# A change to a kernel

A Trainium2 kernel in raw Bass. Each change is traced through the code before it is run; then its result is given, and at the end why.

## The kernel

This version passes the check below. Parts that the changes do not touch are left out, as marked.

~~~python
from contextlib import ExitStack
import numpy as np
import concourse.bass as bass
from concourse import mybir
F32 = mybir.dt.float32
F32R = mybir.dt.float32r
BF16 = mybir.dt.bfloat16
ALU = mybir.AluOpType
ACT = mybir.ActivationFunctionType
AX_X = mybir.AxisListType.X
P = 128
UNITS = 16
T = 256
TT = T // P
D = 256
KD = D // P
H, HD = 16, 16
GT = P // H
# ... lines 19 to 27 left out
SLOT_FULL = 16 * (UNITS // 2)
class Unit:
    def __init__(self, pair, offset, least):
        self.pair, self.offset = pair, offset
        self.index = 2 * pair + offset
        self.slot = offset % 2
        self.turn = pair + offset // 2
        self.least = least
    def has(self, back):
        return self.least >= back
    def before(self, back):
        return Unit(self.pair, self.offset - back, self.least - back)
def nth(u, per_unit, k, loops=0):
    return u.index * per_unit + (k + loops * UNITS * per_unit)
def landed(u, dmas=1, loops=0):
    return u.turn * (16 * dmas) + 16 * dmas + loops * SLOT_FULL * dmas
def over_units(eng, units, stages):
    last = max(lag for lag, _ in stages)
    deepest = 4 if last <= 2 else 6
    assert last + 2 <= deepest and units % 2 == 0
    def step(t, pair=None):
        for lag, emit in stages:
            if pair is not None:
                emit(Unit(pair, t - lag, deepest - lag))
            elif 0 <= t - lag < units:
                emit(Unit(0, t - lag, t - lag))
    for t in range(deepest):
        step(t)
    with eng.Fori(deepest // 2, units // 2) as pair:
        for t in range(2):
            step(t, pair)
    for t in range(units, units + last):
        step(t)
def decoder(nc, x, ctx_512, Wq, Wk, Wv, lam, g1, g2, g3, W1, W2,
            xWq, xbq, xWk, xbk, xWv, xbv, wi, bi, wo, bo, lora_A, lora_B, gate_w, gate_b, out):
    assert x.shape == (UNITS, T, D)
    with ExitStack() as ctx:
        names = set()
        def sb(name, shape, dt=F32, where=ctx):
            return where.enter_context(nc.sbuf_tensor(name, shape, dt))
        def sem(name):
            assert name not in names
            names.add(name)
            return ctx.enter_context(nc.semaphore(name))
        bank = [ctx.enter_context(nc.psum_tensor(f"bank{i}", [P, 512], F32)) for i in range(8)]
        def pair(name, shape, where=ctx):
            return [sb(name + "_hi", shape, F32R, where), sb(name + "_lo", shape, F32R, where)]
# ... lines 75 to 86 left out
        g1c = sb("g1c", [P, KD])
# ... lines 88 to 96 left out
        slotmask = sb("slotmask", [P, GT])
        tril = sb("tril", [P, EX, EX])
        mhalf = sb("mhalf", [P, GROUPS])
        qkv_d = nc.dram_tensor("qkv_scratch", (3, UNITS, T, D), F32).ap()
        w_d = nc.dram_tensor("attn_scratch", (UNITS, T, D), F32).ap()
        x1_d = nc.dram_tensor("x1_scratch", (UNITS, T, D), F32).ap()
        x2_d = nc.dram_tensor("x2_scratch", (UNITS, T, D), F32).ap()
# ... lines 104 to 109 stand in the diff
            for key in ("k", "v", "w1", "w2", "xq"):
# ... lines 111 to 130 left out
        s_w = {k: sem("w_" + k) for k in ("early", "late", "small")}
# ... lines 132 to 136 left out
        s_wlo = sem("weight_lo")
# ... lines 138 to 144 left out
        s_foldlo = sem("fold_lo")
        ln_in = [sem(f"ln_in{i}") for i in range(2)]
        ln_stats, ln_var, ln_ved, ln_rstd = sem("ln_stats"), sem("ln_var"), sem("ln_var_eps"), sem("ln_rstd")
        ln_norm, ln_turned, ln_hi, ln_lo = sem("ln_norm"), sem("ln_turned"), sem("ln_hi"), sem("ln_lo")
# ... lines 149 to 154 stand in the diff
            a_ve = sb("a_ve", [P, 2, TT], F32, a)
            a_rs = sb("a_rs", [P, 2, TT], F32, a)
            a_xn = sb("a_xn", [P, 2, TT, D], F32, a)
            a_xT = [pair(f"a_xT{i}", [P, KD, T], a) for i in range(2)]
# ... lines 159 to 163 left out
        with ExitStack() as a:
# ... lines 165 to 173 left out
            h_qd = sb("h_qd", [P, 2, 3, GT, 512], BF16, a)
            h_kd = sb("h_kd", [P, 2, 3, GT, 512], BF16, a)
# ... lines 176 to 180 left out
        h_kdd = [sem(f"h_kdd{i}") for i in range(2)]
# ... lines 182 to 187 stand in the diff
            m_ss = sb("m_ss", [P, TT * H], F32, a)
# ... lines 189 to 195 left out
            m_t3 = sb("m_t3", [P, TT, D], F32, a)
# ... lines 197 to 203 stand in the diff
        m_xin = [sem(f"m_xin{i}") for i in range(2)]
# ... lines 205 to 207 left out
        m_turned, m_hi, m_lo = sem("m_turned"), sem("m_hi"), sem("m_lo")
# ... lines 209 to 214 stand in the diff
            c_mv = sb("c_mv", [P, 2, TT, 2], F32, a)
# ... lines 216 to 221 left out
            c_xT = [pair(f"c_xT{i}", [P, KD, T], a) for i in range(2)]
            c_ch = [pair(f"c_ch{i}", [P, TT, C], a) for i in range(2)]
            c_cT = [pair(f"c_cT{i}", [P, T], a) for i in range(2)]
            c_uT = [pair(f"c_uT{i}", [P, T], a) for i in range(2)]
# ... lines 226 to 231 left out
            c_pT = pair("c_pT", [P, TT, T], a)
            c_oT = pair("c_oT", [P, T], a)
# ... lines 234 to 241 left out
        c_o, c_ohi, c_olo = sem("c_o"), sem("c_ohi"), sem("c_olo")
# ... lines 243 to 255 stand in the diff
            f_mx = sb("f_mx", [P, TT], F32, a)
# ... lines 257 to 267 left out
            f_vs2 = sb("f_vs2", [P, TT], F32, a)
# ... lines 269 to 280 stand in the diff
        f_xbd = sem("f_xbd")
# ... lines 282 to 286 left out
        jobs = []
        for k in range(KD):
            jobs.append((blocks("q", (0, 1), k) + blocks("k", (0, 1), k), wqkvT, (k, 0, 512), k))
        for k in range(KD):
            jobs.append((blocks("v", (0, 1), k), wqkvT, (k, 512, 768), k))
        for key, dst in (("w1", w1T), ("w2", w2T)):
            jobs.append((blocks(key, (0, 1), 0) + blocks(key, (0, 1), 1), dst, None, None))
        EARLY = len(jobs)
        for k in range(KD):
            for half in range(2):
                jobs.append((blocks("wi", range(4 * half, 4 * half + 4), k), wiT, (k, 512 * half, 512 * half + 512), None))
        for j in range(0, FT, 2):
            jobs.append((blocks("wo", (0, 1), j) + blocks("wo", (0, 1), j + 1), woT, ("rows", j), None))
# ... lines 300 to 304 left out
        def target(part, at):
            if at is None:
                return part[:, :, :].rearrange("p a b -> p (a b)")
            if at[0] == "rows":
                return part[:, at[1]:at[1] + 2, :].rearrange("p a b -> p (a b)")
            if at[0] == "flat":
                return part[:, at[1]:at[1] + 512]
            return part[:, at[0], at[1]:at[2]]
# ... lines 313 to 315 left out
        def apart(eng):
            eng.sem_inc(s_passed, 1)
# ... lines 318 to 322 left out
            return ap.rearrange("p (e g) -> p e g", e=HD)
# ... lines 324 to 329 stand in the diff
            for dst, src in loads:
                sp.dma_start(dst if len(dst.shape) < 3 else dst[:, :, :], src).then_inc(s_w["early"], 16)
            small = [(g1c[:, :], g1.rearrange("(k p) -> p k", p=P)),
                     (lamt[:, :], lam.rearrange("(a n) -> a n", a=1).broadcast_to([P, 4])),
                     (g3row[:, :], g3.rearrange("(a n) -> a n", a=1).broadcast_to([P, D])),
                     (bvrow[:, :], xbv.rearrange("(a n) -> a n", a=1).broadcast_to([P, D])),
                     (gbrow[:, :], gate_b.rearrange("(a n) -> a n", a=1).broadcast_to([P, EX])),
                     (g2raw[:, 0, :], g2.rearrange("(a n) -> a n", a=1).broadcast_to([P, HD])),
                     (bic[:, :], bi.rearrange("(k p) -> p k", p=P)),
                     (bqc[:, :], xbq.rearrange("(k p) -> p k", p=P)),
# ... lines 340 to 345 stand in the diff
                    (nat["la"][:, 0, :], lora_A.rearrange("e r d -> (e r) d")),
                    (nat["gw"][0:EX, 0, :], gate_w)]
            late += [(nat["lb"][:, :, e, :], lora_B[e].rearrange("(m p) r -> p m r", p=P)) for e in range(EX)]
# ... lines 349 to 376 stand in the diff
            def load_q(u):
                if u.has(2):
                    sp.wait_ge(h_part["q"][3], nth(u, 1, -1))
                apart(sp)
                sp.dma_start(h_q[:, u.slot].rearrange("p (g e) -> p g e", e=HD), regroup(u, 0)).then_inc(h_qin[u.slot], 16)
            def store_w(u):
                sp.wait_ge(h_wd, nth(u, 1, 1))
                apart(sp)
                sp.dma_start(w_d[u.index].rearrange("(g t) (h e) -> t h g e", t=GT, e=HD),
                             h_w[:, :].rearrange("p (g e) -> p g e", e=HD)).then_inc(stored[u.slot], 16)
            def spread_k(u):
                sp.wait_ge(h_part["k"][3], nth(u, 1, 1))
                if u.has(2):
                    apart(sp)
                    sp.wait_ge(h_kv, nth(u, 1, -1))
                apart(sp)
# ... lines 393 to 407 stand in the diff
                apart(sp)
                sp.dma_start(m_x[:, u.slot], x_t[u.index]).then_inc(m_xin[u.slot], 16)
            def store_x1(u):
# ... lines 411 to 426 stand in the diff
                    apart(sp)
                    sp.wait_ge(c_cturned, nth(u, 1, -1))
                apart(sp)
                sp.dma_start(c_c[:, u.slot], ctx_t[u.index]).then_inc(c_cin[u.slot], 16)
            def store_x2(u):
# ... lines 432 to 453 stand in the diff
            for n, (a, b) in enumerate(((1, 0), (0, 1), (0, 0))):
# ... lines 455 to 458 left out
        def _(pe):
            pe.wait_ge(s_const, 1)
            pe.wait_ge(s_w["early"], 16 * N_EARLY)
            for n, (blks, _, _, _) in enumerate(jobs):
                if n == EARLY:
                    pe.wait_ge(s_w["late"], 16 * N_LATE)
# ... lines 465 to 490 left out
            pe.wait_ge(s_stage, len(jobs))
# ... lines 492 to 497 left out
            def turn_x(u):
                pe.wait_ge(ln_norm, nth(u, 1, 1, 0))
# ... lines 500 to 502 left out
            def project(u):
                pe.wait_ge(ln_lo, nth(u, 1, 1, 0))
                pe.wait_ge(s_wlo, len(jobs))
# ... lines 506 to 525 left out
            pe.wait_ge(a_elud, 2 * UNITS)
            pe.wait_ge(a_vcopy, UNITS)
# ... lines 528 to 536 left out
            def heads_kv(u):
                pe.wait_ge(h_kdd[u.slot], landed(u, GT))
# ... lines 539 to 541 left out
                grouped(bank[u.slot], h_kd[:, u.slot], h_vp[:, u.slot]).then_inc(h_kv, 1)
# ... lines 543 to 549 left out
            pe.wait_ge(h_wd, UNITS)
# ... lines 551 to 555 left out
            def hidden(u):
                pe.wait_ge(m_lo, nth(u, 1, 1))
                if u.has(2):
                    pe.wait_ge(m_gelu, nth(u, 1, -1))
# ... lines 560 to 565 left out
            def mixed(u):
                pe.wait_ge(m_glo, nth(u, 1, 1))
# ... lines 568 to 576 left out
            pe.wait_ge(m_yd, UNITS)
            def turn_context(u):
                pe.wait_ge(c_cin[u.slot], landed(u))
# ... lines 580 to 584 left out
            def turn_cx(u):
                pe.wait_ge(ln_norm, nth(u, 1, 1, 1))
# ... lines 587 to 631 left out
            pe.wait_ge(c_yd, 2 * UNITS)
            def turn_f(u):
                pe.wait_ge(ln_norm, nth(u, 1, 1, 2))
                if u.has(1):
                    pe.wait_ge(ln_lo, nth(u, 1, 0, 2))
                turn(bank[0], f_xn[:, u.slot]).then_inc(ln_turned, 1)
# ... lines 638 to 695 left out
            def fed(j):
                def emit(u):
                    pe.wait_ge(f_hlo, nth(u, 4, j + 1))
                    if j == 0 and u.has(1):
                        pe.wait_ge(f_yd, nth(u, 2, 0))
                    for i in range(TT):
                        for f in (2 * j, 2 * j + 1):
                            ins = product(pe, bank[3][:, i * D:(i + 1) * D],
                                          lambda p: f_hT[u.slot][p][:, f, i * P:(i + 1) * P],
                                          lambda p: woT[p][:, f, :], i == 0 and f == 0, f == FT - 1, True)
                    if j == 3:
                        ins.then_inc(f_o, 1)
# ... lines 708 to 711 left out
        def _(act):
            act.wait_ge(s_w["small"], 16 * N_SMALL)
            for n, (blks, _, _, k) in enumerate(jobs):
                width = len(blks) * P
                act.wait_ge(s_turn, n + 1)
                if n >= 2:
                    act.wait_ge(s_wlo, n - 1)
# ... lines 719 to 727 left out
            act.activation(wbkrow[:, :], bank[7][:, 0:D], ACT.Copy).then_inc(s_folde, 1)
# ... lines 729 to 736 stand in the diff
                    act.wait_ge(a_v, nth(u, 1, -1))
                act.activation(flat(a_xT[u.slot][0][:, :, :]), bank[4 * u.slot][:, :], ACT.Copy).then_inc(ln_hi, 1)
            def a_exps(i):
                def emit(u):
                    b = bank[4 * u.slot + 1 + i]
                    act.wait_ge(a_qk, nth(u, 2, i + 1))
                    if u.has(1):
                        act.wait_ge(a_elud, nth(u, 2, i - 1))
                    act.activation(a_exp[:, i], b[:, :], ACT.Relu, scale=-1.0).then_inc(a_negd, 1)
                    act.wait_ge(a_negd, nth(u, 2, i + 1))
                    act.activation(a_exp[:, i], a_exp[:, i], ACT.Exp, scale=-1.0).then_inc(a_expd, 1)
                return emit
            def a_values(u):
                act.wait_ge(a_v, nth(u, 1, 1))
                if u.has(2):
                    act.wait_ge(a_stored[u.slot], u.turn * 48)
                act.activation(a_out[:, u.slot, :, 2 * D:3 * D],
# ... lines 754 to 761 stand in the diff
                act.wait_ge(h_part[key][1], nth(u, 1, 1))
                act.activation(dst[:, 1], h_r[:, r], ACT.Copy).then_inc(h_part[key][2], 1)
            def kv_parts(u):
                act.wait_ge(h_kin[u.slot], landed(u))
                if u.has(1):
                    act.wait_ge(h_kdd[u.before(1).slot], landed(u.before(1), GT))
                part1("k", in_e(h_kp[:, 0]), by_e(h_k[:, u.slot]))
            def kv_rest(u):
                act.wait_ge(h_vin[u.slot], landed(u))
                if u.has(2):
                    act.wait_ge(h_kv, nth(u, 1, -1))
# ... lines 773 to 775 left out
            def q_parts(u):
                act.wait_ge(h_qin[u.slot], landed(u))
# ... lines 778 to 782 left out
            def m_parts(u):
                act.wait_ge(h_kv, nth(u, 1, 1))
# ... lines 785 to 788 left out
            def w_copy(u):
                act.wait_ge(h_out, nth(u, 1, 1))
                if u.has(1):
# ... lines 792 to 799 stand in the diff
# ... lines 800 to 808 left out
            def m_split(u):
# ... lines 810 to 812 left out
# ... lines 813 to 824 stand in the diff
# ... lines 825 to 844 left out
            def c_osplit(u):
                act.wait_ge(c_o, nth(u, 1, 1))
                if u.has(1):
# ... lines 848 to 855 stand in the diff
                    act.wait_ge(f_base, nth(u, 4, -4))
                act.activation(flat(f_xT[u.slot][0][:, :, :]), bank[0][:, :], ACT.Copy).then_inc(ln_hi, 1)
# ... lines 858 to 891 left out
        def _(dve):
# ... lines 893 to 895 left out
            dve.wait_ge(s_w["small"], 16 * N_SMALL)
# ... lines 897 to 903 left out
            for n, (blks, dst, at, k) in enumerate(jobs):
# ... lines 905 to 907 left out
                if n % 2:
                    dve.wait_ge(s_whi, n + 1)
                    dve.wait_ge(s_wlo, n)
                    dve.tensor_tensor(target(dst[1], at), stage[:, n % 2, 0:width],
                                      target(dst[0], at).bitcast(F32), ALU.subtract).then_inc(s_wlo, 1)
            dve.wait_ge(s_lamexp, 1)
            dve.tensor_tensor(ldiff[:, :], lexp[:, 1:2], lexp[:, 0:1], ALU.subtract).then_inc(s_lam, 1)
            dve.wait_ge(s_lam, 2)
            dve.tensor_scalar(qfac[:, :], ldiff[:, :], LAMBDA_INIT, HEAD_SCALE, ALU.subtract, ALU.mult).then_inc(s_foldlo, 1)
            dve.wait_ge(s_folde, 5)
# ... lines 918 to 925 stand in the diff
# ... lines 926 to 928 left out
                apart(dve)
# ... lines 930 to 932 left out
            def normalise(u, loops, src, mv, rs, dst):
                dve.wait_ge(ln_rstd, nth(u, 1, 1, loops))
                for i in range(TT):
                    ins = dve.tensor_scalar(dst[:, u.slot, i, :], src[:, u.slot, i, :], mv[:, u.slot, i, 0:1],
                                            rs[:, u.slot, i:i + 1], ALU.subtract, ALU.mult)
                ins.then_inc(ln_norm, 1)
            def low(u, hi_done, hi, lo, src, done, loops=0):
                dve.wait_ge(hi_done, nth(u, 1, 1, loops))
                dve.tensor_tensor(lo, src, hi.bitcast(F32), ALU.subtract).then_inc(done, 1)
            def a_moments(u):
                moments(u, 0, xin, a_st, a_mv)
            def a_normalise(u):
                if u.has(2):
                    dve.wait_ge(ln_turned, nth(u, 1, -1, 0))
                normalise(u, 0, xin, a_mv, a_rs, a_xn)
# ... lines 948 to 950 left out
            def a_elus(i):
                def emit(u):
                    dve.wait_ge(a_expd, nth(u, 2, i + 1))
                    if u.has(1):
                        dve.wait_ge(a_fin, nth(u, 6, 3 * i - 3))
                    dve.scalar_tensor_tensor(out=a_elu[:, i], in0=bank[4 * u.slot + 1 + i][:, :], scalar=0.0,
# ... lines 957 to 964 stand in the diff
                    dve.wait_ge(h_part[key][3], nth(u, 1, 0))
                dve.tensor_tensor(h_r[:, r], src, dst[:, 0], ALU.subtract).then_inc(h_part[key][1], 1)
            def part3(u, key, dst, r):
                dve.wait_ge(h_part[key][2], nth(u, 1, 1))
                dve.tensor_tensor(dst[:, 2], h_r[:, r], dst[:, 1], ALU.subtract).then_inc(h_part[key][3], 1)
# ... lines 970 to 973 left out
            def m_rest(u):
                dve.wait_ge(h_kv, nth(u, 1, 1))
# ... lines 976 to 978 left out
            def spread_q(part):
                def emit(u):
# ... lines 981 to 986 stand in the diff
                    ins.then_inc(h_qdd, 1)
# ... lines 988 to 995 stand in the diff
# ... lines 996 to 998 left out
            def m_heads(u):
                dve.wait_ge(m_rhd, nth(u, 1, 1))
                wide = m_rh[:, u.slot].rearrange("p (n o) -> p n o", o=1).broadcast_to([P, TT * H, HD])
# ... lines 1002 to 1021 left out
            def m_with_x(u):
                dve.wait_ge(m_xin[u.slot], landed(u))
# ... lines 1024 to 1029 left out
            def m_gsplit(u):
                dve.wait_ge(m_gelu, nth(u, 1, 1))
# ... lines 1032 to 1040 stand in the diff
                if u.has(2):
                    dve.wait_ge(stored[u.slot], u.turn * 16 + 1 * SLOT_FULL)
# ... lines 1043 to 1050 stand in the diff
                if u.has(2):
# ... lines 1052 to 1061 left out
            def c_usplit(u):
# ... lines 1063 to 1067 left out
                dve.scalar_tensor_tensor(out=c_uT[u.slot][1][:, :], in0=bank[2][:, 0:T], scalar=bqk[:, 0:1],
                                         in1=c_uT[u.slot][0][:, :].bitcast(F32), op0=ALU.add,
                                         op1=ALU.subtract).then_inc(c_ulo, 1)
            def c_max(u):
# ... lines 1072 to 1080 left out
                dve.scalar_tensor_tensor(out=c_nb[:, :], in0=c_r[:, u.slot], scalar=bqbk[:, 0:1], in1=c_mr[:, :],
                                         op0=ALU.add, op1=ALU.subtract).then_inc(c_nbd, 1)
# ... lines 1083 to 1090 left out
            def c_residual(u):
# ... lines 1092 to 1094 left out
                if u.has(2):
                    dve.wait_ge(stored[u.slot], u.turn * 16 + 2 * SLOT_FULL)
                for i in range(TT):
                    dve.scalar_tensor_tensor(out=c_y[:, u.slot, i], in0=bank[6 + u.slot][:, i * D:(i + 1) * D],
                                             scalar=c_inv[:, i:i + 1], in1=c_xb[:, u.slot, i],
# ... lines 1100 to 1107 stand in the diff
                if u.has(2):
                    dve.wait_ge(ln_turned, nth(u, 1, -1, 2))
                normalise(u, 2, f_x, f_mv, f_rs, f_xn)
            def f_low(u):
                low(u, ln_hi, flat(f_xT[u.slot][0][:, :, :]), flat(f_xT[u.slot][1][:, :, :]), bank[0][:, :], ln_lo, 2)
# ... lines 1113 to 1118 left out
            def f_shift(u):
                chain["n"] = 0
                dve.wait_ge(f_lturned, nth(u, 1, 1))
                link(u, dve.tensor_tensor(f_lg[:, :, :], bank[1][:, 0:TT * P].rearrange("p (i e) -> p i e", i=TT)[:, :, 0:EX],
                                          gbrow[:, :].rearrange("p (o e) -> p o e", o=1).broadcast_to([P, TT, EX]), ALU.add))
                link(u, dve.tensor_reduce(f_mx[:, :], f_lg[:, :, :], AX_X, ALU.max))
                dve.tensor_tensor(f_sh[:, :, :], f_lg[:, :, :],
                                  f_mx[:, :].rearrange("p (i o) -> p i o", o=1).broadcast_to([P, TT, EX]),
                                  ALU.subtract).then_inc(f_top1, 1)
# ... lines 1128 to 1169 left out
            def f_masked(u):
# ... lines 1171 to 1177 left out
                dve.tensor_tensor(f_ad[:, 1], f_ad[:, 1], f_ad[:, 0], ALU.subtract).then_inc(f_adm, 1)
# ... lines 1179 to 1181 left out
                hi, lo = (flat(f_adT[u.slot][p][:, :, :]) for p in range(2))
                dve.tensor_copy(hi, flat(f_ad[:, :, :])).then_inc(f_adhi, 1)
                dve.wait_ge(f_adhi, nth(u, 1, 1))
                dve.tensor_tensor(lo, flat(f_ad[:, :, :]), hi.bitcast(F32), ALU.subtract).then_inc(f_adlo, 1)
            def hidden_split(j):
                def emit(u):
                    dve.wait_ge(f_hsd, nth(u, 4, j + 1))
                    if j == 0 and u.has(2):
                        dve.wait_ge(f_o, nth(u, 1, -1))
                    hi, lo = (flat(f_hT[u.slot][p][:, 2 * j:2 * j + 2, :]) for p in range(2))
                    dve.tensor_copy(hi, f_hs[:, j % 2]).then_inc(f_hhi, 1)
                    dve.wait_ge(f_hhi, nth(u, 4, j + 1))
                    dve.tensor_tensor(lo, f_hs[:, j % 2], hi.bitcast(F32), ALU.subtract).then_inc(f_hlo, 1)
# ... lines 1195 to 1199 left out
            def f_residual(i):
                def emit(u):
                    dve.wait_ge(f_vkd, nth(u, 1, 1))
                    dve.wait_ge(f_o, nth(u, 1, 1))
                    if i == 0:
                        dve.wait_ge(f_xbd, nth(u, 1, 1))
                        if u.has(2):
                            dve.wait_ge(stored[u.slot], u.turn * 16 + 3 * SLOT_FULL)
                    dve.scalar_tensor_tensor(out=f_y[:, u.slot, i], in0=bank[3][:, i * D:(i + 1) * D],
                                             scalar=f_vk[:, u.slot, i:i + 1], in1=f_xb[:, u.slot, i],
                                             op0=ALU.mult, op1=ALU.add).then_inc(f_yd, 1)
                return emit
            dve.wait_ge(s_w["small"], 16 * (N_SMALL + 1))
# ... lines 1213 to 1216 left out
        def _(pool):
# ... lines 1218 to 1225 left out
            pool.affine_select(out=slotmask[:, :], in_=slotmask[:, :], compare_op=ALU.is_ge, fill=0.0, base=0,
                               pattern=[[-H, GT]], channel_multiplier=1).then_inc(s_cleared, 1)
            pool.wait_ge(s_cleared, 4)
            pool.affine_select(out=slotmask[:, :], in_=slotmask[:, :], compare_op=ALU.is_gt, fill=0.0, base=H,
                               pattern=[[H, GT]], channel_multiplier=-1)
            pool.wait_ge(s_const, 1)
            pool.tensor_copy(identb[:, :], identf[:, :])
            for n, (blks, dst, at, k) in enumerate(jobs):
                if n % 2 == 0:
                    width = len(blks) * P
                    pool.wait_ge(s_whi, n + 1)
                    if n:
# ... lines 1238 to 1245 stand in the diff
                pool.tensor_scalar(tmp, src, scale, add, ALU.mult, ALU.add).then_inc(step_sem, 1)
                pool.wait_ge(step_sem, nth(u, 1, 1, loops))
                pool.tensor_tensor(out_ap, tmp, mhalf[:, 0:width], ALU.pow).then_inc(done, 1)
            def a_rstds(u):
                if u.has(2):
                    pool.wait_ge(ln_norm, nth(u, 1, -1, 0))
                rstd(u, ln_ved, (ln_var, nth(u, 1, 1, 0)), a_mv[:, u.slot, :, 1], 1.0 + RMS_EPS, RMS_EPS * LN_EPS,
                     a_ve[:, u.slot], a_rs[:, u.slot], TT, ln_rstd, 0)
            def a_final(u):
                for i in range(TT):
                    pool.wait_ge(a_elud, nth(u, 2, i + 1))
                    if i == 0 and u.has(2):
                        pool.wait_ge(a_stored[u.slot], u.turn * 48)
                    apart(pool)
                    for lo, hi, fac in ((0, P, HEAD_SCALE), (P, D, qfac[:, 0:1]), (D, 2 * D, 1.0)):
                        pool.tensor_scalar(a_out[:, u.slot, i, lo:hi], a_elu[:, i, lo:hi], -1.0, fac,
                                           ALU.add, ALU.mult).then_inc(a_fin, 1)
            wide_flat = h_kd[:, :, :, :, :].rearrange("p s n t c -> p (s n t c)").bitcast(F32)
            quarter = 3 * GT * 512 // 4
            def h_zero(u):
# ... lines 1266 to 1273 stand in the diff
                    pool.wait_ge(h_part["v"][3], nth(u, 1, 1))
                elif u.has(1):
                    pool.wait_ge(h_part["q" if key == "v" else "k"][3], nth(u, 1, 0))
                pool.tensor_tensor(r, src, dst, ALU.subtract).then_inc(h_part[key][1], 1)
            def h_rests(u):
# ... lines 1279 to 1281 left out
                pool.tensor_tensor(h_vp[:, u.slot, 2], h_r[:, 1], h_vp[:, u.slot, 1], ALU.subtract).then_inc(h_part["v"][3], 1)
# ... lines 1283 to 1290 stand in the diff
                rstd(u, m_msd, (m_ssd, nth(u, 1, 1)), m_ss[:, :], 1.0 / HD, RMS_EPS, m_ms[:, u.slot], m_rh[:, u.slot], TT * H, m_rhd)
            def m_rthird(u):
                if u.has(1):
# ... lines 1294 to 1301 stand in the diff
                rstd(u, ln_ved, (ln_var, nth(u, 1, 1, 1)), c_mv[:, u.slot, :, 1], 1.0, LN_EPS,
                     c_ve[:, u.slot], c_rs[:, u.slot], TT, ln_rstd, 1)
            def c_natural(u):
                pool.wait_ge(c_cin[u.slot], landed(u))
                if u.has(2):
                    pool.wait_ge(c_o, nth(u, 1, -1))
                hi, lo = (flat(c_ch[u.slot][p][:, :, :]) for p in range(2))
                apart(pool)
                pool.tensor_scalar(hi, flat(c_c[:, u.slot]), 1.0, 0.0, ALU.mult, ALU.add).then_inc(c_cnhi, 1)
                pool.wait_ge(c_cnhi, nth(u, 1, 1))
                pool.tensor_tensor(lo, flat(c_c[:, u.slot]), hi.bitcast(F32), ALU.subtract).then_inc(c_cnlo, 1)
            def c_products(u):
                pool.wait_ge(ln_norm, nth(u, 1, 1, 1))
# ... lines 1315 to 1321 left out
                pool.wait_ge(ln_in[u.slot], landed(u, 1, 1))
                for i in range(TT):
# ... lines 1324 to 1331 stand in the diff
                rstd(u, ln_ved, (ln_var, nth(u, 1, 1, 2)), f_mv[:, u.slot, :, 1], 1.0, LN_EPS,
                     f_ve[:, u.slot], f_rs[:, u.slot], TT, ln_rstd, 2)
            def f_sums(j):
                def emit(u):
                    pool.wait_ge(f_h1d, nth(u, 4, j + 1))
                    pool.wait_ge(f_h2d, nth(u, 4, j + 1))
                    if j >= 2 or u.has(1):
                        pool.wait_ge(f_hlo, nth(u, 4, j - 1))
                    pool.tensor_tensor(f_hs[:, j % 2], f_h1[:, j % 2], f_h2[:, j % 2], ALU.add).then_inc(f_hsd, 1)
                return emit
            over_units(pool, UNITS, [(1, f_rstds), (3, f_sums(0)), (3, f_sums(1)), (3, f_sums(2)), (3, f_sums(3))])
# ... lines 1343 to 1361 left out
~~~

## The check

Each version is built for the chip and then run in the instruction-level simulator with its race detector on. The run must end, and the outputs must be finite and agree with the reference within bounds. A version can fail by a data race, a semaphore race, a deadlock, NaN or inf, wrong values, a read of memory that it has not written, or a refusal by the build. The simulator fills memory that was never written with NaN and refuses most reads of bytes that still belong to an earlier tile.

## Change 1, to the kernel above

~~~diff
--- before.py
+++ after.py
@@ -104,6 +104,12 @@
         def tiles(dram):
             return dram.rearrange("u (i p) f -> u p i f", p=P)
         x_t, x1_t, x2_t, out_t, ctx_t = map(tiles, (x, x1_d, x2_d, out, ctx_512))
+        MIX = 3 * 1024 + 26 * 256 + 2 * 3 * GT * 512 // 2
+        PROJECT = MIX - 37 * 256
+        CROSS = MIX - (48 * 256 + 48)
+        def below(name, words, where):
+            if words:
+                sb("below_" + name, [P, words], F32, where)
         with ExitStack() as a:
             n_in = sb("n_in", [P, 2, D], F32, a)
             nat = {"q": n_in}
@@ -149,6 +155,7 @@
         a_stored = [sem(f"a_stored{i}") for i in range(2)]
         stored = [sem(f"stored{i}") for i in range(2)]
         with ExitStack() as a:
+            below("project", PROJECT, a)
             xin = sb("xin", [P, 2, TT, D], F32, a)
             a_st = sb("a_st", [P, 2, TT, 6], F32, a)
             a_mv = sb("a_mv", [P, 2, TT, 2], F32, a)
@@ -182,6 +189,7 @@
         h_qdd = sem("h_qdd")
         h_kv, h_out, h_wd = sem("h_kv"), sem("h_out"), sem("h_wd")
         with ExitStack() as a:
+            below("mix", MIX, a)
             m_w = sb("m_w", [P, 2, TT, D], F32, a)
             m_x = sb("m_x", [P, 2, TT, D], F32, a)
             m_sq = sb("m_sq", [P, TT, D], F32, a)
@@ -197,7 +205,7 @@
             m_a2 = sb("m_a2", [P, 2, TT, D], F32, a)
             m_xa = sb("m_xa", [P, 2, TT, D], F32, a)
             m_aT = [pair(f"m_aT{i}", [P, KD, T], a) for i in range(2)]
-            m_g = sb("m_g", [P, 2, 512], F32, a)
+            m_g = sb("m_g", [P, 512], F32, a)
             m_hT = [pair(f"m_hT{i}", [P, KD, T], a) for i in range(2)]
             m_y = sb("m_y", [P, 2, TT, D], F32, a)
         m_win = [sem(f"m_win{i}") for i in range(2)]
@@ -209,6 +217,7 @@
         m_h, m_gelu, m_ghi, m_glo = sem("m_h"), sem("m_gelu"), sem("m_ghi"), sem("m_glo")
         m_o, m_yd = sem("m_o"), sem("m_yd")
         with ExitStack() as a:
+            below("cross", CROSS, a)
             c_x = sb("c_x", [P, 2, TT, D], F32, a)
             c_c = sb("c_c", [P, 2, TT, C], F32, a)
             c_st = sb("c_st", [P, 2, TT, 6], F32, a)
@@ -243,13 +252,20 @@
         c_f, c_yd = sem("c_f"), sem("c_yd")
         with ExitStack() as a:
             borow = sb("borow", [P, D], F32, a)
+            f_xn = sb("f_xn", [P, 2, TT, D], F32, a)
+            f_xT = [pair(f"f_xT{i}", [P, KD, T], a) for i in range(2)]
+            f_adT = [pair(f"f_adT{i}", [P, 2, T], a) for i in range(2)]
+            f_h1 = sb("f_h1", [P, 2, 512], F32, a)
+            f_h2 = sb("f_h2", [P, 2, 512], F32, a)
+            f_hs = sb("f_hs", [P, 2, 512], F32, a)
+            f_y = sb("f_y", [P, 2, TT, D], F32, a)
+        with ExitStack() as a:
+            below("feed", MIX, a)
             f_x = sb("f_x", [P, 2, TT, D], F32, a)
             f_st = sb("f_st", [P, 2, TT, 6], F32, a)
             f_mv = sb("f_mv", [P, 2, TT, 2], F32, a)
             f_ve = sb("f_ve", [P, 2, TT], F32, a)
             f_rs = sb("f_rs", [P, 2, TT], F32, a)
-            f_xn = sb("f_xn", [P, 2, TT, D], F32, a)
-            f_xT = [pair(f"f_xT{i}", [P, KD, T], a) for i in range(2)]
             f_lT = sb("f_lT", [P, T], F32, a)
             f_a = sb("f_a", [P, 2, T], F32, a)
             f_lg = sb("f_lg", [P, TT, EX], F32, a)
@@ -269,12 +285,7 @@
             f_xb = sb("f_xb", [P, 2, TT, D], F32, a)
             f_m = sb("f_m", [P, 2, TT, EX, R], BF16, a)
             f_ad = sb("f_ad", [P, 2, T], F32, a)
-            f_adT = [pair(f"f_adT{i}", [P, 2, T], a) for i in range(2)]
-            f_h1 = sb("f_h1", [P, 2, 512], F32, a)
-            f_h2 = sb("f_h2", [P, 2, 512], F32, a)
-            f_hs = sb("f_hs", [P, 2, 512], F32, a)
             f_hT = [pair(f"f_hT{i}", [P, FT, T], a) for i in range(2)]
-            f_y = sb("f_y", [P, 2, TT, D], F32, a)
         f_la, f_lTd, f_ad_, f_lturned = sem("f_la"), sem("f_lTd"), sem("f_acopied"), sem("f_lturned")
         f_top1, f_exd, f_vsd, f_md = sem("f_top1"), sem("f_exd"), sem("f_vsd"), sem("f_md")
         f_mT, f_adm, f_adhi, f_adlo = sem("f_mT"), sem("f_adm"), sem("f_adhi"), sem("f_adlo")
@@ -324,6 +335,18 @@
         block = ctx.enter_context(nc.Block())
         @block.sync
         def _(sp):
+            def first_two(load):
+                for n in range(2):
+                    load(Unit(0, n, n))
+            def but_first_two(load):
+                return lambda u: None if isinstance(u.index, int) and u.index < 2 else load(u)
+            def with_last(emit):
+                return lambda u: emit() if isinstance(u.index, int) and u.index == UNITS - 1 else None
+            def load_x(u):
+                if u.has(2):
+                    sp.wait_ge(ln_norm, nth(u, 1, -1, 0))
+                    apart(sp)
+                sp.dma_start(xin[:, u.slot], x_t[u.index]).then_inc(ln_in[u.slot], 16)
             loads = [(nat["q"][:, m, :], Wq.rearrange("(h e) f -> e h f", e=HD)[8 * m:8 * m + 8]) for m in range(2)]
             loads += [(nat[k], w.rearrange("(m p) f -> p m f", p=P)) for k, w in
                       (("k", Wk), ("v", Wv), ("w1", W1), ("w2", W2), ("xq", xWq), ("xk", xWk), ("xv", xWv))]
@@ -340,6 +363,7 @@
                      (bkc[:, :], xbk.rearrange("(k p) -> p k", p=P))]
             for dst, src in small:
                 sp.dma_start(dst, src, allow_slow_non_contiguous=True).then_inc(s_w["small"], 16)
+            first_two(load_x)
             sp.wait_ge(s_gclear, 1)
             late = [(nat["wi"][:, :, :], wi.rearrange("(m p) d -> p m d", p=P)),
                     (nat["wo"][:, :, :], wo.rearrange("(m p) f -> p m f", p=P)),
@@ -349,28 +373,20 @@
             for dst, src in late:
                 sp.dma_start(dst, src).then_inc(s_w["late"], 16)
             assert (len(loads), len(small), len(late)) == (N_EARLY, N_SMALL, N_LATE)
-            sp.wait_ge(s_foldlo, 3)
-            sp.wait_ge(s_wlo, len(jobs))
-            def load_x(u):
-                if u.has(2):
-                    sp.wait_ge(ln_norm, nth(u, 1, -1, 0))
-                apart(sp)
-                sp.dma_start(xin[:, u.slot], x_t[u.index]).then_inc(ln_in[u.slot], 16)
             def store_qkv(u):
                 sp.wait_ge(a_fin, nth(u, 2 * 3, 6))
                 sp.wait_ge(a_vcopy, nth(u, 1, 1))
                 for s in range(3):
                     sp.dma_start(tiles(qkv_d[s])[u.index],
                                  a_out[:, u.slot, :, s * D:(s + 1) * D]).then_inc(a_stored[u.slot], 16)
-            over_units(sp, UNITS, [(0, load_x), (2, store_qkv)])
-            for i in range(2):
-                sp.wait_ge(a_stored[i], 3 * SLOT_FULL)
             def regroup(u, s):
                 return qkv_d[s, u.index].rearrange("(g t) (h e) -> t h g e", t=GT, e=HD)
             def load_kv(u):
                 if u.has(2):
                     sp.wait_ge(h_part["k"][3], nth(u, 1, -1))
                     sp.wait_ge(h_part["v"][3], nth(u, 1, -1))
+                    apart(sp)
+                sp.wait_ge(a_stored[u.slot], landed(u, 3))
                 apart(sp)
                 for dst, s, landing in ((h_k, 1, h_kin), (h_v, 2, h_vin)):
                     sp.dma_start(dst[:, u.slot].rearrange("p (g e) -> p g e", e=HD), regroup(u, s)).then_inc(landing[u.slot], 16)
@@ -393,15 +409,25 @@
                 for t in range(GT):
                     rows = slice(t * H, (t + 1) * H)
                     sp.dma_start(h_kd[rows, u.slot, :, t, :], h_kp[rows]).then_inc(h_kdd[u.slot], 16)
+            def start_heads():
+                sp.wait_ge(s_foldlo, 3)
+                sp.wait_ge(s_wlo, len(jobs))
+                first_two(load_kv)
+                first_two(load_q)
+            over_units(sp, UNITS, [(0, but_first_two(load_x)), (1, with_last(start_heads)), (2, store_qkv)])
             sp.wait_ge(h_zeroed, 4)
-            over_units(sp, UNITS, [(0, load_kv), (0, load_q), (1, spread_k), (4, store_w)])
-            for i in range(2):
-                sp.wait_ge(stored[i], 1 * SLOT_FULL)
             def load_w(u):
                 if u.has(2):
                     sp.wait_ge(m_n1d, nth(u, 1, -1))
+                    apart(sp)
+                sp.wait_ge(stored[u.slot], landed(u))
                 apart(sp)
                 sp.dma_start(m_w[:, u.slot], tiles(w_d)[u.index]).then_inc(m_win[u.slot], 16)
+            def start_mix():
+                sp.wait_ge(h_kv, UNITS)
+                first_two(load_w)
+            over_units(sp, UNITS, [(0, but_first_two(load_kv)), (0, but_first_two(load_q)), (1, spread_k),
+                                   (3, with_last(start_mix)), (4, store_w)])
             def load_mx(u):
                 if u.has(2):
                     sp.wait_ge(m_xad, nth(u, 1, -1))
@@ -411,16 +437,18 @@
                 sp.wait_ge(m_yd, nth(u, 1, 1))
                 apart(sp)
                 sp.dma_start(x1_t[u.index], m_y[:, u.slot]).then_inc(stored[u.slot], 16)
-            over_units(sp, UNITS, [(0, load_w), (2, load_mx), (4, store_x1)])
-            for i in range(2):
-                sp.wait_ge(stored[i], 2 * SLOT_FULL)
             def load_x1(u):
                 if u.has(2):
                     sp.wait_ge(c_xbd, nth(u, 1, -1))
                     apart(sp)
                     sp.wait_ge(ln_norm, nth(u, 1, -1, 1))
+                    apart(sp)
+                sp.wait_ge(stored[u.slot], landed(u, 1, 1))
                 apart(sp)
                 sp.dma_start(c_x[:, u.slot], x1_t[u.index]).then_inc(ln_in[u.slot], 16)
+            def start_cross():
+                first_two(load_x1)
+            over_units(sp, UNITS, [(0, but_first_two(load_w)), (2, load_mx), (2, with_last(start_cross)), (4, store_x1)])
             def load_context(u):
                 if u.has(2):
                     sp.wait_ge(c_cnlo, nth(u, 1, -1))
@@ -432,22 +460,25 @@
                 sp.wait_ge(c_yd, nth(u, 2, 2))
                 apart(sp)
                 sp.dma_start(x2_t[u.index], c_y[:, u.slot]).then_inc(stored[u.slot], 16)
-            over_units(sp, UNITS, [(1, load_context), (0, load_x1), (3, store_x2)])
-            for i in range(2):
-                sp.wait_ge(stored[i], 3 * SLOT_FULL)
-            sp.dma_start(borow[:, :], bo.rearrange("(a n) -> a n", a=1).broadcast_to([P, D])).then_inc(s_w["small"], 16)
             def load_x2(u):
                 if u.has(2):
                     sp.wait_ge(ln_norm, nth(u, 1, -1, 2))
                     apart(sp)
                     sp.wait_ge(f_xbd, nth(u, 1, -1))
+                    apart(sp)
+                sp.wait_ge(stored[u.slot], landed(u, 1, 2))
                 apart(sp)
                 sp.dma_start(f_x[:, u.slot], x2_t[u.index]).then_inc(ln_in[u.slot], 16)
+            def start_feed():
+                sp.dma_start(borow[:, :], bo.rearrange("(a n) -> a n", a=1).broadcast_to([P, D])).then_inc(s_w["small"], 16)
+                first_two(load_x2)
+            over_units(sp, UNITS, [(1, load_context), (0, but_first_two(load_x1)), (1, with_last(start_feed)),
+                                   (3, store_x2)])
             def store_out(u):
                 sp.wait_ge(f_yd, nth(u, 2, 2))
                 apart(sp)
                 sp.dma_start(out_t[u.index], f_y[:, u.slot]).then_inc(stored[u.slot], 16)
-            over_units(sp, UNITS, [(0, load_x2), (4, store_out)])
+            over_units(sp, UNITS, [(0, but_first_two(load_x2)), (4, store_out)])
             for i in range(2):
                 sp.wait_ge(stored[i], 4 * SLOT_FULL)
         def product(pe, acc, left, right, first=True, last=True, skip=False):
@@ -729,8 +760,6 @@
             act.activation(bqbk[:, :], bank[7][:, D:D + 1], ACT.Copy).then_inc(s_folde, 1)
             act.activation(bqk[:, :], bank[7][:, D + 8:D + 9], ACT.Copy).then_inc(s_folde, 1)
             act.activation(xwv[0][:, :], nat["xv"][:, 0, :], ACT.Copy).then_inc(s_folde, 1)
-            act.wait_ge(s_foldlo, 3)
-            act.wait_ge(s_wlo, len(jobs))
             def a_split(u):
                 act.wait_ge(ln_turned, nth(u, 1, 1, 0))
                 if u.has(2):
@@ -754,8 +783,6 @@
                                bank[4 * u.slot + 3][:, :].rearrange("p (i d) -> p i d", i=TT),
                                ACT.Copy).then_inc(a_vcopy, 1)
             over_units(act, UNITS, [(2, a_exps(0)), (2, a_exps(1)), (1, a_split), (2, a_values)])
-            for i in range(2):
-                act.wait_ge(a_stored[i], 3 * SLOT_FULL)
             def part1(key, dst, src):
                 act.activation(dst, src, ACT.Copy).then_inc(h_part[key][0], 1)
             def part2(u, key, dst, r):
@@ -792,8 +819,6 @@
                     act.wait_ge(stored[u.before(1).slot], landed(u.before(1)))
                 act.activation(h_w[:, :], bank[2 + u.slot][:, :], ACT.Copy).then_inc(h_wd, 1)
             over_units(act, UNITS, [(2, q_parts), (1, kv_parts), (2, q_second), (1, kv_rest), (4, w_copy), (2, m_parts)])
-            for i in range(2):
-                act.wait_ge(stored[i], 1 * SLOT_FULL)
             def m_squares(u):
                 act.wait_ge(m_win[u.slot], landed(u))
                 if u.has(1):
@@ -813,12 +838,10 @@
                 act.activation(flat(m_aT[u.slot][0][:, :, :]), bank[u.slot][:, :], ACT.Copy).then_inc(m_hi, 1)
             def m_gelus(u):
                 act.wait_ge(m_h, nth(u, 1, 1))
-                if u.has(2):
-                    act.wait_ge(m_glo, nth(u, 1, -1))
-                act.activation(m_g[:, u.slot], bank[2 + u.slot][:, :], ACT.Gelu).then_inc(m_gelu, 1)
+                if u.has(1):
+                    act.wait_ge(m_glo, nth(u, 1, 0))
+                act.activation(m_g[:, :], bank[2 + u.slot][:, :], ACT.Gelu).then_inc(m_gelu, 1)
             over_units(act, UNITS, [(4, m_gelus), (3, m_split), (2, m_squares3), (0, m_squares)])
-            for i in range(2):
-                act.wait_ge(stored[i], 2 * SLOT_FULL)
             def c_context(u):
                 act.wait_ge(c_cturned, nth(u, 1, 1))
                 if u.has(2):
@@ -848,8 +871,6 @@
                     act.wait_ge(c_f, nth(u, 1, 0))
                 act.activation(c_oT[0][:, :], bank[5][:, 0:T], ACT.Copy).then_inc(c_ohi, 1)
             over_units(act, UNITS, [(2, c_context), (3, c_psplit), (3, c_osplit), (1, c_split), (2, c_exps)])
-            for i in range(2):
-                act.wait_ge(stored[i], 3 * SLOT_FULL)
             def f_split(u):
                 act.wait_ge(ln_turned, nth(u, 1, 1, 2))
                 if u.has(2):
@@ -918,8 +939,6 @@
             dve.tensor_tensor(flat(mT[1][:, :, :]), bank[6][:, 0:2 * C], flat(mT[0][:, :, :]).bitcast(F32),
                               ALU.subtract).then_inc(s_foldlo, 1)
             dve.tensor_tensor(xwv[1][:, :], nat["xv"][:, 0, :], xwv[0][:, :].bitcast(F32), ALU.subtract).then_inc(s_foldlo, 1)
-            dve.wait_ge(s_foldlo, 3)
-            dve.wait_ge(s_wlo, len(jobs))
             def moments(u, loops, src, st, mv):
                 dve.wait_ge(ln_in[u.slot], landed(u, 1, loops))
                 for i in range(TT):
@@ -957,8 +976,6 @@
                                              in1=a_exp[:, i], op0=ALU.max, op1=ALU.add).then_inc(a_elud, 1)
                 return emit
             over_units(dve, UNITS, [(1, a_moments), (1, a_normalise), (2, a_elus(0)), (1, a_low), (2, a_elus(1))])
-            for i in range(2):
-                dve.wait_ge(a_stored[i], 3 * SLOT_FULL)
             def rest(u, key, src, dst, r):
                 dve.wait_ge(h_part[key][0], nth(u, 1, 1))
                 if u.has(1):
@@ -981,6 +998,9 @@
                     dve.wait_ge(h_part["q"][(0, 2, 3)[part]], nth(u, 1, 1))
                     if part == 0 and u.has(2):
                         dve.wait_ge(h_out, nth(u, 1, -1))
+                    if part == 0 and isinstance(u.index, int) and u.index == 0:
+                        for i in range(2):
+                            dve.wait_ge(a_stored[i], 3 * SLOT_FULL)
                     for t in range(GT):
                         ins = dve.tensor_scalar(h_qd[:, u.slot, part, t, :], h_qp[:, part], slotmask[:, t:t + 1],
                                                 None, ALU.mult)
@@ -988,8 +1008,6 @@
                 return emit
             over_units(dve, UNITS, [(2, spread_q(0)), (2, q_part3), (1, k_part3), (2, spread_q(1)), (2, spread_q(2)),
                                     (2, m_rest), (2, m_part3)])
-            for i in range(2):
-                dve.wait_ge(stored[i], 1 * SLOT_FULL)
             def m_sums(u):
                 dve.wait_ge(m_sqd, nth(u, 1, 1))
                 if u.has(1):
@@ -1032,9 +1050,9 @@
                 if u.has(2):
                     dve.wait_ge(m_o, nth(u, 1, -1))
                 hi, lo = (flat(m_hT[u.slot][p][:, :, :]) for p in range(2))
-                dve.tensor_copy(hi, m_g[:, u.slot]).then_inc(m_ghi, 1)
+                dve.tensor_copy(hi, m_g[:, :]).then_inc(m_ghi, 1)
                 dve.wait_ge(m_ghi, nth(u, 1, 1))
-                dve.tensor_tensor(lo, m_g[:, u.slot], hi.bitcast(F32), ALU.subtract).then_inc(m_glo, 1)
+                dve.tensor_tensor(lo, m_g[:, :], hi.bitcast(F32), ALU.subtract).then_inc(m_glo, 1)
             def m_residual(u):
                 dve.wait_ge(m_o, nth(u, 1, 1))
                 dve.wait_ge(m_xad, nth(u, 1, 1))
@@ -1043,8 +1061,6 @@
                 dve.tensor_tensor(flat(m_y[:, u.slot]), bank[4 + u.slot][:, :], flat(m_xa[:, u.slot]), ALU.add).then_inc(m_yd, 1)
             over_units(dve, UNITS, [(3, m_third), (3, m_sum), (2, m_heads), (4, m_gsplit), (3, m_low), (3, m_with_x),
                                     (4, m_residual), (0, m_sums)])
-            for i in range(2):
-                dve.wait_ge(stored[i], 2 * SLOT_FULL)
             def c_moments(u):
                 moments(u, 1, c_x, c_st, c_mv)
             def c_normalise(u):
@@ -1100,8 +1116,6 @@
                                              op0=ALU.mult, op1=ALU.add).then_inc(c_yd, 1)
             over_units(dve, UNITS, [(1, c_moments), (2, c_clow), (2, c_usplit), (3, c_plow), (1, c_normalise),
                                     (2, c_constant), (2, c_max), (3, c_olow), (1, c_low), (3, c_residual)])
-            for i in range(2):
-                dve.wait_ge(stored[i], 3 * SLOT_FULL)
             def f_moments(u):
                 moments(u, 2, f_x, f_st, f_mv)
             def f_normalise(u):
@@ -1238,8 +1252,7 @@
                         pool.wait_ge(s_wlo, n)
                     pool.tensor_tensor(target(dst[1], at), stage[:, n % 2, 0:width],
                                        target(dst[0], at).bitcast(F32), ALU.subtract).then_inc(s_wlo, 1)
-            pool.wait_ge(s_foldlo, 3)
-            pool.wait_ge(s_wlo, len(jobs))
+            pool.wait_ge(s_foldlo, 1)
             def rstd(u, step_sem, ready, src, scale, add, tmp, out_ap, width, done, loops=0):
                 pool.wait_ge(*ready)
                 apart(pool)
@@ -1266,8 +1279,6 @@
                 if isinstance(u.index, int) and u.index < 4:
                     pool.memset(wide_flat[:, u.index * quarter:(u.index + 1) * quarter], 0.0).then_inc(h_zeroed, 1)
             over_units(pool, UNITS, [(1, a_rstds), (2, a_final), (0, h_zero)])
-            for i in range(2):
-                pool.wait_ge(a_stored[i], 3 * SLOT_FULL)
             def rest(u, key, src, dst, r):
                 pool.wait_ge(h_part[key][0], nth(u, 1, 1))
                 if key == "q":
@@ -1283,8 +1294,6 @@
             def h_qrest(u):
                 rest(u, "q", by_e(h_q[:, u.slot]), in_e(h_qp[:, 0]), in_e(h_r[:, 1]))
             over_units(pool, UNITS, [(2, h_qrest), (1, h_rests)])
-            for i in range(2):
-                pool.wait_ge(stored[i], 1 * SLOT_FULL)
             def m_rheads(u):
                 if u.has(2):
                     pool.wait_ge(m_n1d, nth(u, 1, -1))
@@ -1294,8 +1303,6 @@
                     pool.wait_ge(m_t3d, nth(u, 2, 0))
                 rstd(u, m_m3d, (m_s3d, nth(u, 2, 2)), m_s3[:, :], 1.0 / D, RMS_EPS, m_m3[:, :], m_r3[:, :], TT, m_r3d)
             over_units(pool, UNITS, [(1, m_rheads), (2, m_rthird)])
-            for i in range(2):
-                pool.wait_ge(stored[i], 2 * SLOT_FULL)
             def c_rstds(u):
                 if u.has(2):
                     pool.wait_ge(ln_norm, nth(u, 1, -1, 1))
@@ -1324,8 +1331,6 @@
                     ins = pool.tensor_tensor(c_xb[:, u.slot, i], c_x[:, u.slot, i], bvrow[:, :], ALU.add)
                 ins.then_inc(c_xbd, 1)
             over_units(pool, UNITS, [(1, c_rstds), (2, c_products), (2, c_natural)])
-            for i in range(2):
-                pool.wait_ge(stored[i], 3 * SLOT_FULL)
             def f_rstds(u):
                 if u.has(2):
                     pool.wait_ge(ln_norm, nth(u, 1, -1, 2))
~~~

### Trace

1. Hunks in order.
- Sizes: MIX, PROJECT, CROSS and `below` padding buffers.
- Scopes: project, mix and cross are raised. `m_g` shrinks to one slot. Feed splits into a low part (`borow`, `f_xn`, `f_xT`, `f_adT`, `f_h1`, `f_h2`, `f_hs`, `f_y`) and a high part at MIX.
- SP: `first_two`, `but_first_two`, `with_last`. The first two loads of a phase go out during the previous phase. Phase waits on `a_stored`/`stored` become per-unit waits.
- ACT, DVE, Pool: phase waits are removed. Pool keeps `s_foldlo` 1. `spread_q` gains a full `a_stored` wait. `m_gelus` waits `m_glo` of the previous unit.

2. Layout in words per partition. GT=8, so MIX = 3072+6656+12288 = 22016, PROJECT = 12544, CROSS = 9680. `h_qd` and `h_kd` take 12288 words each. If the unseen h lines take 9728 words, as the formula says, `h_qd` is 9728..22016 and `h_kd` 22016..34304. The project buffers come to about 36*256 words plus small ones, under 37*256, so they end below `h_kd`. The low feed part is 256+1024+2048+2048+3*1024+1024 = 9472, under 9680.

3. Do early `xin` loads hit staging? `xin` starts at 12544. The staging declarations are partly left out. Its visible members (weights, wi, wo) suggest less, but the exact sum cannot be formed.

4. Pool now enters with `s_foldlo` 1. Its setup read in `a_final` is `qfac`, and the first `s_foldlo` increment is on the `qfac` instruction. Later DVE increments follow in FIFO order. `h_zero` writes only 22016 and up, above the project buffers. Closed.

5. PSUM banks 6 and 7 are read by setup folds. Can PE overwrite them early? `turn_x` needs `ln_norm`, which DVE gives only after its own `dve.wait_ge(s_folde, 5)` and the reads of bank 6. The ACT reads of bank 7 are counted in `s_folde`. `project` also waits `s_wlo`. These close the banks and the weights.

6. `with_last(start_heads)`, lag 1: unit 15 falls at t=16, in the epilogue, where the index is an int. The loop runs t=4..15 with symbolic indices, so nothing fires there. It waits `s_foldlo` 3 and `s_wlo` all, so staging is dead before `h_q`, `h_k`, `h_v` are loaded low. `store_qkv(14)` and `(15)` follow, and nothing that `start_heads` waits for needs them.

7. Can `a_stored[0]` >= 48 be met by unit 2's DMAs? `a_final(2)` and `a_values(2)` wait `u.turn * 48` = 48 before filling `a_out`, and the store waits on both. So unit 2 cannot add before unit 0 is full. At unit 15 `landed(u, 3)` = 7*48+48 = 384 = 3*SLOT_FULL. `load_q` follows `load_kv` on SP.

8. ACT, DVE and Pool start heads while the last qkv stores run. Their writes before `spread_q` lie below 9728. `h_qd` overlays `a_out`, `xin` and the rest, and `spread_q(0)` waits both `a_stored` at 384. That implies `a_fin`, `a_vcopy` and all their inputs are done. `slotmask` reaches DVE through `a_fin`, later in Pool order.

9. `start_mix`, lag 3: t=18, waiting `h_kv` 16. Is it a cycle with `store_w(14)`, still behind it? ACT at t=17 runs `w_copy(13)`, which needs store 12, issued at t=16. `kv_rest(15)` is at t=16. `spread_k(15)` was issued at t=16. The visible `heads_kv` lines need none of `store_w(14)` or `(15)`, though the PE stage list is left out. After `h_kv` 16 the `h_kd` bytes under `m_w` are dead. Other mix engines start behind `m_win`.

10. `stored` now mixes phases. `load_w(14)` waits `stored[0]` >= 128. Could `store_x1(0)` fill in? ACT's `w_copy(15)` waits `stored[0]` for unit 14 before `m_squares(0)`, so no. For slot 1, `store_w(15)` (t=19) may be in flight beside `store_x1(1)`. The first dependent wait is `m_residual(3)`: 16+128 = 144, the exact total, since `store_x1(3)` is not issued yet. `load_w(15)` waits 128, but SP has already passed `store_x1(9)`, whose residual waited 192. Safe.

11. The DMA warning is that a shared semaphore's count can be filled by a later transfer. For x1 to x2, `m_residual(14)` and `(15)` wait 7*16+128 = 240, so units 12 and 13 have landed. Units 14 and 15 meet exact totals at `c_residual(2)` and `(3)`, 272, before `load_x1(14)`. The same chain serves x2 and `f_residual`: 400.

12. `m_g` single slot: `m_gelus(1)` waits `m_glo` 1, the lo read of unit 0, which follows the hi read in DVE order. DVE `m_gsplit(0)` at t=4 comes after `m_third(1)`, `m_sum(1)` and `m_heads(2)`, which need ACT work from t<=4. ACT `m_gelus(1)` is at t=5. No cycle. A middle unit 8 waits 8, unit 15 waits 15.

13. `start_cross`, lag 2: t=17. `c_x` at 9680 overlays `h_qd` and perhaps 48 words of the last low h buffer. `h_wd` 16 was passed, and `store_w(15)` landed before `load_w(15)`, so those bytes are dead. The unseen c buffers decide whether cross ends exactly at MIX. 48*256+48 fits the visible ones (44 chunks plus unseen).

14. `start_feed`, lag 1: t=16. `borow` and low feed lie below CROSS. `f_x` at MIX overlays mix bytes, dead since `m_yd` 16. `m_y` stores landed by `load_x1(15)` at 256. `load_x2(0)` waits 272. DVE waits `s_w["small"]` 16*(N_SMALL+1) before `borow` is used. A cross buffer reaching past MIX would meet `f_x`; the lines are left out.

15. PE across phases: `a_elud`, `a_vcopy`, `h_wd`, `m_yd`, `c_yd` waits stand, so bank reuse stays ordered without the removed waits.

16. Space: mix starts at 22016, and its visible buffers are about 42*256 words with several unseen. The previous peak was near 34304 above the constants. Mix may end slightly above that, and persistent weights are large. The total cannot be formed, so a build refusal is possible but unsupported.

17. Weighing: no printed line gives a certain fault. The riskiest new access is the early `m_w` load over `h_kd`, closed by `sp.wait_ge(h_kv, UNITS)`. The next is `h_qd` over `a_out`, closed by the added `a_stored` waits. The remaining risk is hidden sizes, which would show as a race or a lack of space. The forecast is a pass.

Verdict before the run: it passes the check (chance of passing: 77 in 100).

### Result

The version failed with a semaphore race.

~~~text
SemaphoreRace: SP (I-718) increments semaphore 119:ln_in1 from 256 to 272 and is not ordered after DVE (I-8788)'s wait for it >= 256, which can be met by SP (I-693) (incremented it to 256) and also by this update: on hardware the wait may pass after either.
~~~

## Trying a fix

`ln_in1` counts 16 per load: eight `load_x` reach 128, eight `load_x1` reach 256. SP's I-693 is `load_x1` of unit 15, and DVE's I-8788 is the wait in `c_moments` of unit 15. SP's I-718 is `load_x2` of unit 1, raising 256 to 272.

The change's `start_feed` issues it at t=16, one step after I-693. Its `stored` wait, 272, concerns the store of unit 1 and orders nothing after unit 15's load or its reader. The removed phase waits did. Pool's `ln_in` wait for unit 15 is exposed likewise.

The repair must place both feed loads after the counted increments. SP waiting for 256 on both semaphores in `start_feed` covers DVE and Pool alike. `start_cross` needs none: `store_qkv` of unit 15 already waited on projection's results.

~~~diff
--- before.py
+++ after.py
@@ -472,4 +472,6 @@
             def start_feed():
                 sp.dma_start(borow[:, :], bo.rearrange("(a n) -> a n", a=1).broadcast_to([P, D])).then_inc(s_w["small"], 16)
+                for i in range(2):
+                    sp.wait_ge(ln_in[i], 2 * SLOT_FULL)
                 first_two(load_x2)
             over_units(sp, UNITS, [(1, load_context), (0, but_first_two(load_x1)), (1, with_last(start_feed)),
~~~

The two feed loads now follow the landing of all `load_x1` transfers, so the steps to 272 are ordered after the increments counted to 256. The new waits need only DMAs that SP issued by t=15, so `store_x2` of units 13 to 15 behind them creates no cycle. Semaphore totals and space are unchanged. The remaining risk is a hidden feed-phase fault or an overlap in left-out buffers; the `stored` chains recount soundly, so a pass is likely. Chance of passing: 85 in 100.

The patched version failed with a data race.

~~~text
RaceCondition: Single-core race (core 0)
WRITE(c_y) without proper synchronization with prior op WRITE(f_x) that updates ln_in0 to 272, but this WRITE only waited on ln_in0 >= 256. The prior op is SDMA packets on HWDGE queue of SP (qSPDynamicHW) engines 0,1,2,3,4,5,6,7,8,9,10,11,12,13,14,15 (#380 on engine 0).
Prior Instruction I-717 :  SP DMACopy out=[dt.float32@f_x_set:[[1024, 128], [256, 2], [1, 256]]] in=[dt.float32@x2_scratch_set:[[256, 128], [32768, 2], [1, 256]]] queue=qSPDynamicHW mode=Copy oob_is_err=True cce_op=AluOpType.bypass single_packet=False ant_dge_precooked=True  update:S[ln_in0]+=16
[cut]
~~~

### A second try, on top of the first

The semaphore race is gone and an overlap that it hid now shows. The printed part of the message (it is cut) says that a write to `c_y` follows I-717, the early `load_x2` into `f_x`, knowing only `ln_in0` 256. So `c_y` and `f_x` share bytes, as step 14 feared.

`f_x` begins at MIX, 22016. `CROSS` leaves 48*256+48 = 12336 words, and the cross scope evidently needs more. Likely the left-out small buffers exceed the 48 words. The change's `CROSS` line is the fault.

Waiting for the `c_y` writes would block `start_feed` on stores that SP has yet to issue. Low feed ends at 9472, 37*256, so 208 words below 9680 lie unused. `CROSS` can start exactly there, at MIX - 49*256.

~~~diff
--- before.py
+++ after.py
@@ -107,5 +107,5 @@
         MIX = 3 * 1024 + 26 * 256 + 2 * 3 * GT * 512 // 2
         PROJECT = MIX - 37 * 256
-        CROSS = MIX - (48 * 256 + 48)
+        CROSS = MIX - 49 * 256
         def below(name, words, where):
             if words:
~~~

Cross gains 208 words under MIX and still starts where low feed ends, so `f_x` and `c_y` part if the excess is at most 208. The early `c_x` load then covers 208 more words of the low heads buffers, which are dead by `start_cross`. No space total grows. The main risk is a larger excess in left-out cross buffers; the small ones alone should fit, which makes a pass the likelier outcome. Chance of passing: 77 in 100.

The patched version passed the check.

The run confirms that both faults are gone (the patched version was not run on a chip). The `ln_in` wait cures the semaphore race; its slot 0 half adds nothing, since `store_x2(12)` already ordered that slot, so "must place both" overstates the need. The `CROSS` move cures the overlap, though its size was guessed at left-out lines: 208 words sufficed, and the exact excess stays unknown. The change's early loads all remain.

## Why change 1 failed

An increment that a wait did not count is safe if it is ordered after that wait, or after the increments that the wait counted. `load_x2(1)` had neither: its unit fails `u.has(2)`, so the `ln_norm` and `f_xbd` waits are skipped. Slot 0 was ordered, because `c_moments(14)` precedes `c_residual(12)` on DVE.

The second rule concerns bytes: a load issued before the old phase ends needs space that no live buffer of that phase shares. Step 14 had named this risk for `f_x`.

Before the change, SP waited `stored[i]` for `3 * SLOT_FULL`, all x2 stores, before any feed load. That protected both the count and the bytes.

A chip could be harmed (not run). The Trainium skill's DMA page says two transfers in flight on one semaphore can fill each other's count, so `c_moments(15)` could read stale rows.

The trace in hindsight. Step 14 missed the first fault and foresaw the second. It checked `start_feed` for bytes and for `stored` at 272, and never asked who still waited on the semaphore in `.then_inc(ln_in[u.slot], 16)`. Steps 7, 10 and 11 made that check for `a_stored` and `stored`, but left out `ln_in`, which DMAs also raise in several phases. So step 17's "no printed line gives a certain fault" is false, and so is its claim that only hidden sizes remained at risk.

For the first fault the printed lines sufficed: `moments` waits `landed(u, 1, loops)`, `first_two` passes `Unit(0, n, n)`, and the stage lists put `start_feed` at t=16, beside `c_moments(15)`.

The second rested on left-out lines. Step 13's "44 chunks plus unseen" is unsupported, since `C`, which sizes `c_c` and `c_ch`, is not printed, and the second run shows that the `CROSS` allowance was too small. The risk that step 14 named was real, yet step 17 still forecast a pass. The `stored` arithmetic of steps 10 and 11 recounts correctly.

To carry over. When first loads are hoisted ahead of a removed phase barrier, check each landing semaphore shared across phases: for each old-phase wait on it, on any engine, that does not count the new load's increment, that increment must be ordered after the wait or after the increments which the wait counted, above all where `has(2)` skips the slot-reuse waits. Check also that the loaded bytes overlap no buffer of the old phase that is still in use.
